# A change to a kernel

A Trainium2 kernel in raw Bass. Each change is traced through the code before it is run; then its result is given, and at the end why.

## The inputs

The reference program's inputs, by name, type and shape:

~~~text
L0_attn_a_x: float32 [1, 1024, 512]
L0_attn_a_wq_a: float32 [128, 512]
L0_attn_a_q_a_ln_w: float32 [128]
L0_attn_a_wq_b: float32 [4096, 128]
L0_attn_a_wkv_a: float32 [96, 512]
L0_attn_a_kv_a_ln_w: float32 [32]
L0_attn_a_wkv_b: float32 [6144, 32]
L0_attn_a_wo: float32 [512, 4096]
L0_attn_b_W_in: float32 [2048, 512]
L0_attn_b_conv_w: float32 [1024, 4]
L0_attn_b_conv_b: float32 [1024]
L0_attn_b_W_x: float32 [64, 1024]
L0_attn_b_W_dt: float32 [1024, 32]
L0_attn_b_b_dt: float32 [1024]
L0_attn_b_A_log: float32 [1024, 16]
L0_attn_b_D: float32 [1024]
L0_attn_b_W_out: float32 [512, 1024]
L0_ffn_W_gate: float32 [1376, 512]
L0_ffn_W_up: float32 [1376, 512]
L0_ffn_W_down: float32 [512, 1376]
~~~

## The kernel

This version passes the check below. Parts that the changes do not touch are left out, as marked.

~~~python
import math
from contextlib import ExitStack
import numpy as np
import concourse.bass as bass
from concourse import mybir
F32 = mybir.dt.float32
F32R = mybir.dt.float32r
BF16 = mybir.dt.bfloat16
ALU = mybir.AluOpType
ACT = mybir.ActivationFunctionType
AX_X = mybir.AxisListType.X
P = 128
S, DM = 1024, 512
NT = S // P
# ... lines 15 to 24 left out
FF = 1376
FT = -(-FF // P)
DI, NS, KC, RK = 1024, 16, 4, 32
DJ = DI // P
CH = 512
NCH = S // CH
TPC = CH // P
# ... lines 32 to 47 left out
        self.sem, self.base = handle, base
    def __call__(self, value):
        return self.sem, self.base + value
def layer(nc, x, wq_a, q_ln, wq_b, wkv_a, kv_ln, wkv_b, wo, w_in, conv_w, conv_b, w_x, w_dt, b_dt,
# ... lines 52 to 55 left out
    def sem(name):
        return top.enter_context(nc.semaphore(name))
    with top:
        bank = [top.enter_context(nc.psum_tensor(f"bank{i}", [P, 512], F32)) for i in range(8)]
        X = sb_in(top, "X", [P, NT, DM])
        scan_space = ExitStack()
        dA, dBu, Hs, DT, DTU = ([sb_in(scan_space, f"{n}{i}", [P, CH]) for i in range(ring)]
                                for n, ring in (("dA", 3), ("dBu", 3), ("Hs", 4), ("DT", 2), ("DTU", 2)))
        ssT = sb_in(scan_space, "ssT", [2 * (RK + 2 * NS), S])
# ... lines 65 to 67 left out
        ident = sb_in(top, "ident", [P, P])
# ... lines 69 to 86 left out
        class Norm:
# ... lines 88 to 112 left out
            def tensor_transpose(self, pe, t):
# ... lines 114 to 117 left out
                for c in range(DC):
                    last = pe.transpose(bank[i % 2][:, c * P:(c + 1) * P], Xn[i % 2][:, c * P:(c + 1) * P], ident[:])
                last.then_inc(self.psum_full.sem, 1)
            def scalar_high(self, act, t):
                i, b, cols = self.tile(t)
                act.wait_ge(*self.psum_full(i + 1))
                act.copy(self.high[:, :, cols], b).then_inc(self.high_done.sem, 1)
# ... lines 125 to 187 left out
        with nc.Block() as block:
            @block.sync
            def _(sp):
                rows = x[0].rearrange("(t p) d -> p t d", p=P)
                for i in range(4):
                    sp.dma_start(X[:, 2 * i:2 * i + 2, :], rows[:, 2 * i:2 * i + 2, :]).then_inc(ld_x, 16)
# ... lines 194 to 204 left out
            def _(pool):
                pool.memset(neghalf[:], -0.5).then_inc(const_step, 1)
                pool.memset(ident[:], 0.0).then_inc(const_step, 1)
                pool.memset(ones[:], 1.0).then_inc(consts, 1)
                pool.wait_ge(const_step, 2)
                pool.affine_select(out=ident[:], in_=ident[:], compare_op=ALU.not_equal, fill=1.0, base=0,
                                   pattern=[[-1, P]], channel_multiplier=1).then_inc(consts, 1)
                pool.wait_ge(consts, 2)
                pool.tensor_copy(identb[:], ident[:]).then_inc(consts, 1)
                pool.tensor_copy(identr[:], ident[:]).then_inc(consts, 1)
# ... lines 215 to 230 left out
            def _(pe):
                pe.wait_ge(consts, 4)
                pe.wait_ge(ld_a, 32)
                for c in range(DC):
                    if c >= 2:
                        pe.wait_ge(wa_low, c - 1)
                    pe.transpose(bank[2 + c % 2][:, 0:QR], wa_nat[:, c * P:(c + 1) * P], ident[:])
                    pe.transpose(bank[2 + c % 2][:, QR:NQW], wkva_nat[:, c * P:(c + 1) * P],
                                 ident[0:KVR + ROPE, 0:KVR + ROPE]).then_inc(wa_psum, 1)
# ... lines 240 to 258 left out
                for g in range(NG):
                    if g >= 2:
                        pe.wait_ge(wq_low, g - 1)
                    for j in range(HG):
                        h = HG * g + j
                        pe.transpose(bank[2 + g % 2][:, j * ROPE:(j + 1) * ROPE], wqb_nat[NOPE:P, h, :], ident[NOPE:P, NOPE:P])
# ... lines 265 to 269 left out
                for i in range(2):
                    for k in range(4):
                        last = pe.transpose(bank[i][:, k * P:(k + 1) * P], QAn[:, 4 * i + k, :], ident[:])
# ... lines 273 to 275 left out
                for i in range(2):
                    for k in range(4):
                        last = pe.transpose(bank[4 + i][0:QK, k * P:(k + 1) * P], KTM[:, 4 * i + k, :], ident[:])
                    last.then_inc(kt_psum, 1)
            @block.scalar
            def _(act):
                for c in range(DC):
                    act.wait_ge(wa_psum, c + 1)
                    act.copy(WaT[0][:, c, :], bank[2 + c % 2][:, 0:NQW]).then_inc(wa_high, 1)
                for t in range(NT):
                    na.scalar_high(act, t)
                for g in range(NG):
# ... lines 288 to 290 left out
                    for a in range(2):
                        act.copy(dst[:, :, 32 * a:32 * a + 32], src[:, :, a:ROPE:2])
                    act.copy(dst[:, :, ROPE:QW],
                             bank[6 + g % 2][:, 0:HG * KVR].rearrange("p (j w) -> p j w", j=HG)).then_inc(wq_high, 1)
                for i in range(2):
                    act.wait_ge(qn_psum, i + 1)
                    act.copy(QnT[0][:, i * 512:(i + 1) * 512], bank[i][:]).then_inc(qn_high, 1)
                for i in range(2):
                    act.wait_ge(kt_psum, i + 1)
                    act.copy(KTh[:, i * 512:(i + 1) * 512], bank[4 + i][0:QK, :]).then_inc(kt_high, 1)
# ... lines 301 to 366 left out
        with nc.Block() as block:
            @block.sync
            def _(sp):
                sp.dma_start(wv_nat[:], wkv_b.rearrange("(h m) r -> m h r", m=NOPE + VD)[NOPE:NOPE + VD]).then_inc(ld_kv, 16)
                rows = wo.rearrange("(c p) k -> p c k", p=P)
                for q in range(4):
                    if q >= 2:
                        sp.wait_ge(wot_psum, HQ * (q - 1))
                    sp.dma_start(wo_nat[q % 2][:], rows[:, :, q * HQ * VD:(q + 1) * HQ * VD]).then_inc(ld_wo[q], 16)
            @block.tensor
            def _(pe):
                pe.wait_ge(ld_kv, 32)
                for g in range(NG):
                    pe.wait_ge(ld_wo[g // 2], 16)
                    for j in range(HG):
# ... lines 382 to 384 left out
                        for c in range(DC):
                            last = pe.transpose(bank[h % 4][:, c * P:(c + 1) * P],
                                                wo_nat[g // 2 % 2][:, c, (h % HQ) * VD:(h % HQ + 1) * VD], ident[:])
# ... lines 388 to 396 left out
            def _(act):
                for g in range(NG):
                    for h in (HG * g + 1, HG * g + 3):
# ... lines 400 to 403 left out
                        act.copy(woT[:, g % 2, h % HG, :], bank[h % 4][:]).then_inc(wot_done, 1)
                    act.wait_ge(wvo_psum, g + 1)
                    act.copy(WVO[0][:, g, :], bank[6 + g % 2][:]).then_inc(wvo_high, 1)
# ... lines 407 to 494 left out
        with nc.Block() as block:
            @block.tensor
            def _(pe):
# ... lines 498 to 513 left out
                def transpose(n, at):
                    pe.wait_ge(rope_done, at(n + 1, NT))
                    if n >= 1:
                        pe.wait_ge(ql_done, at(n, NT))
                    for j in range(HG):
                        last = pe.transpose(bank[TB][0:QW, j * P:(j + 1) * P], Qtm[n % 2][:, j, :], ident[:])
                    last.then_inc(t_psum, 1)
                def chunk(n, c, at):
# ... lines 522 to 526 left out
                    for i, j in enumerate(heads):
                        last = pe.matmul(b[:, i * m:(i + 1) * m], qh[0:QW, j * P:(j + 1) * P], KTh[0:QW, a:a + m],
                                         start=(i == 0), stop=not diag, skip_group_check=True)
                    if diag:
                        for i in range(len(heads)):
                            last = pe.matmul(b[:, (i + 1) * m - P:(i + 1) * m], identb[:], maskqk[:],
                                             start=False, stop=True, skip_group_check=True)
# ... lines 534 to 560 left out
                def values(x, at):
# ... lines 562 to 565 left out
                    for j in range(HG):
                        last = pe.matmul(bank[OD[n % 2]][32 * j:32 * j + 32, 0:P], KTM[:, k, ROPE:QW],
                                         PT[x % NPT][:, j * P:(j + 1) * P], start=(k == 0), stop=(k == tile_of(n)),
                                         skip_group_check=True)
                    last.then_inc(pv_done, 1)
                def denominator(n, at):
# ... lines 572 to 576 left out
                    for j in range(HG):
                        last = pe.matmul(bank[OD[n % 2]][32 * j:32 * j + 32, P:2 * P], ones[:], src[:, j * P:(j + 1) * P],
                                         start=False, stop=True, skip_group_check=True)
                    last.then_inc(den_psum, 1)
                def side(kind, n, c, at):
                    if kind == "project":
                        project(n, at)
                    elif kind == "transpose":
                        transpose(n, at)
                    elif kind == "chunk":
                        chunk(n, c, at)
                    elif kind == "maxrow":
# ... lines 589 to 605 left out
            def _(dve):
# ... lines 607 to 643 left out
                def side(kind, n, c, at):
                    if kind == "project":
                        rope(n, at)
                    elif kind == "transpose":
                        low_part(n, at)
                    elif kind == "chunk":
                        maxima(n, c, at)
                    elif kind == "denominator":
# ... lines 652 to 689 left out
            def _(act):
                def high_part(n, at):
                    act.wait_ge(t_psum, at(n + 1, NT))
                    act.copy(QT[n % 4][0][0:QW, :], bank[TB][0:QW, :]).then_inc(qh_done, 1)
                def copy_max_row(n, at):
                    act.wait_ge(mrow_psum, at(n + 1, NT))
                    act.copy(QT[n % 4][0][QW:QK, :], bank[TB][QW:QK, :]).then_inc(mrow_done, 1)
                def probabilities(x, at):
# ... lines 698 to 705 left out
                    act.activation(PT[x % NPT][:], bank[ST[x % 3]][:], ACT.Exp, scale=SOFTMAX_SCALE).then_inc(p_done, 1)
                def side(kind, n, at):
                    if kind == "transpose":
                        high_part(n, at)
                    elif kind == "maxrow":
# ... lines 711 to 722 left out
        class FeedForward:
            PIECES = ((0, 2), (2, 5), (5, 8), (8, FT))
            def __init__(self, mem, tag):
                self.SG = [sb_in(mem, f"SG{i}_{tag}", [P, CH]) for i in range(2)]
                self.H = [sb_in(mem, f"H{i}_{tag}", [P, CH]) for i in range(2)]
# ... lines 728 to 746 left out
            def run(self, norm):
                PIECES, SG, H, Wg, Wu, Wd, HT = self.PIECES, self.SG, self.H, self.Wg, self.Wu, self.Wd, self.HT
                rows = [min(P, FF - f * P) for f in range(FT)]
                piece = [next(p for p, (a, b) in enumerate(PIECES) if f < b) for f in range(FT)]
                w_psum, w_high, w_low = (again(n, 3 * FT) for n in ("w_psum", "w_high", "w_low"))
                gate_psum, up_psum, silu_done, h_done, h_high, h_low = (
                    again(n, NCH * FT) for n in ("gate_psum", "up_psum", "silu_done", "h_done", "h_high", "h_low"))
# ... lines 754 to 756 left out
                def weight(f, m, hl):
                    r, b = rows[f], bank[(3 * f + m) % 2]
# ... lines 759 to 761 left out
                with nc.Block() as block:
# ... lines 763 to 774 left out
                    def _(pe):
                        def transpose(f, m):
                            if f >= FT:
                                return
                            i, r, p = 3 * f + m, rows[f], piece[f]
                            b, nat, k = bank[i % 2], self.nat[p % 2], f - PIECES[p][0]
                            if k == 0 and m == 0:
                                pe.wait_ge(*self.ld[p](self.loads[p]))
                            if i >= 2:
                                pe.wait_ge(*w_low(i - 1))
                            for c in range(DC):
                                if m < 2:
                                    last = pe.transpose(b[:, c * P:c * P + r], nat[m][0:r, k, c * P:(c + 1) * P],
                                                        ident[0:r, 0:r])
                                else:
                                    last = pe.transpose(b[0:r, c * P:(c + 1) * P], nat[2][:, c, k * P:k * P + r], ident[:])
                            last.then_inc(w_psum.sem, 1)
                        def product(f, ch, W, m, out, full):
                            r = rows[f]
                            tk = slice(ch * CH, (ch + 1) * CH)
                            for c in range(DC):
                                last = three_products(pe, out[0:r, :], [w[:, c, 0:r] for w in W[f % 2]],
                                                      [x[:, c, tk] for x in XnT], c == 0, c == DC - 1)
                            last.then_inc(full.sem, 1)
                        def down(p, t):
# ... lines 800 to 803 left out
                            for f in range(a, b):
                                last = three_products(pe, bank[6 + i % 2][:], [h[0:rows[f], t * P:(t + 1) * P] for h in HT[f % 4]],
                                                      [w[0:rows[f], :] for w in Wd[f % 5]], f == a, f == b - 1)
# ... lines 807 to 809 left out
                        for f in range(FT):
                            for ch in range(NCH):
                                n = NCH * f + ch
                                if ch == 0:
# ... lines 814 to 817 left out
                                product(f, ch, Wg, 0, bank[2 + n % 2], gate_psum)
                                transpose(f + 1, 1 + ch)
                                if n >= 2:
                                    pe.wait_ge(*h_done(n - 1))
                                product(f, ch, Wu, 1, bank[4 + n % 2], up_psum)
                            p = down_after(f)
                            if p is not None:
                                pe.wait_ge(*w_low(3 * PIECES[p][1]))
                                pe.wait_ge(*h_low(NCH * PIECES[p][1]))
# ... lines 827 to 829 left out
                        for t in range(NT):
                            if t % TPC == 0:
                                pe.wait_ge(*h_low(NCH * (FT - 1) + t // TPC + 1))
# ... lines 833 to 839 left out
                    def _(act):
                        def high(f, m):
                            if f < FT:
                                act.wait_ge(*w_psum(3 * f + m + 1))
                                dst, src = weight(f, m, 0)
                                act.copy(dst, src).then_inc(w_high.sem, 1)
                        def silu(n):
                            r = rows[n // NCH]
# ... lines 848 to 851 left out
                        def hidden_high(n):
                            f, ch = divmod(n, NCH)
                            act.wait_ge(*h_done(n + 1))
                            act.copy(HT[f % 4][0][0:rows[f], ch * CH:(ch + 1) * CH], H[n % 2][0:rows[f], :]).then_inc(h_high.sem, 1)
# ... lines 856 to 871 left out
                    def _(pool):
                        for n in range(NCH * FT):
                            f, ch = divmod(n, NCH)
                            pool.wait_ge(*h_high(n + 1))
                            cols = slice(ch * CH, (ch + 1) * CH)
                            pool.tensor_tensor(HT[f % 4][1][0:rows[f], cols], H[n % 2][0:rows[f], :],
                                               HT[f % 4][0][0:rows[f], cols].bitcast(F32), ALU.subtract).then_inc(h_low.sem, 1)
# ... lines 879 to 882 left out
                    def _(dve):
# ... lines 884 to 888 left out
                        def hidden(n):
                            r = rows[n // NCH]
# ... lines 891 to 930 left out
        with nc.Block() as block:
# ... lines 932 to 936 left out
            def _(act):
                for t in range(NT + 3):
                    if t < NT:
                        if t >= 2:
                            act.wait_ge(attn_psum, t - 1)
                        act.copy(OTs[t % 2][0][:], ot[:, :, t * P:(t + 1) * P]).then_inc(ot_high, 1)
# ... lines 943 to 988 left out
                @block.tensor
                def _(pe):
                    ready = 0
                    for i, t in enumerate(tiles):
                        if i >= 2:
                            pe.wait_ge(*added(i - 1))
                        for k in range(n):
                            last = pe.matmul(bank[2 + i % 2][:], lhs(k, t), rhs(k), start=(k == 0), stop=(k == n - 1))
                        last.then_inc(psum_full.sem, 1)
                        if norm is not None:
                            until = min(ready + 2, done) if ready < done else done + i - 1
                            for u in range(ready, until):
                                norm.tensor_transpose(pe, u)
                            ready = max(ready, until)
                    if norm is not None:
                        for u in range(ready, NT):
                            norm.tensor_transpose(pe, u)
                @block.vector
                def _(dve):
                    if norm is not None:
                        for t in range(done):
                            norm.vector_step(dve, t)
                    for i, t in enumerate(tiles):
                        dve.wait_ge(*psum_full(i + 1))
                        dve.tensor_tensor(X[:, t, :], bank[2 + i % 2][:], X[:, t, :], ALU.add).then_inc(added.sem, 1)
                        if norm is not None:
                            dve.wait_ge(*added(i + 1))
                            norm.vector_step(dve, t)
                    if norm is not None:
                        for t in range(NT, NT + 3):
                            norm.vector_step(dve, t)
                @block.gpsimd
                def _(pool):
                    if norm is not None:
                        for t in range(NT):
                            norm.pool_rstd(pool, t)
                @block.scalar
                def _(act):
                    if norm is not None:
                        for t in range(NT):
                            norm.scalar_high(act, t)
        ssm = ExitStack()
        XS = sb_in(ssm, "XS", [P, DJ, S])
        WoutT = sb_in(ssm, "WoutT", [P, DJ, DM])
        G = sb_in(ssm, "G", [P, DJ, S])
        WxT = sb_in(ssm, "WxT", [P, DJ, RK + 2 * NS])
        WdtT = sb_in(ssm, "WdtT", [RK, DI])
        convw = sb_in(ssm, "convw", [P, DJ, KC])
        convb = sb_in(ssm, "convb", [P, DJ])
        bdt = sb_in(ssm, "bdt", [P, DJ])
        dsk = sb_in(ssm, "dsk", [P, DJ])
        Aneg = sb_in(ssm, "Aneg", [P, DJ, NS])
        state = sb_in(ssm, "state", [P, DJ, NS])
        inp = ExitStack()
        WinT = [[[sb_in(inp, f"WinT{w}{k}{i}", [P, DC, P], F32R) for i in "hl"] for k in range(2)] for w in "xg"]
        win_nat = [sb_in(inp, f"win_nat{i}", [P, 2, DM]) for i in range(3)]
        wout_nat = [sb_in(inp, f"wout_nat{i}", [P, DC, P]) for i in range(3)]
        XP = [sb_in(inp, f"XP{i}", [P, KC - 1 + S]) for i in range(2)]
        acc = [sb_in(inp, f"acc{i}", [P, S]) for i in range(2)]
        wx_nat = sb_in(inp, "wx_nat", [RK + 2 * NS, DI])
        wdt_nat = sb_in(inp, "wdt_nat", [P, DJ, RK])
        inp.close()
        ld_in = [sem(f"ld_in{i}") for i in range(DJ)]
        ld_s, ld_v = sem("ld_s"), sem("ld_v")
        in_psum, in_high, in_low, small_psum, small_done = (sem("in_psum"), sem("in_high"), sem("in_low"),
# ... lines 1054 to 1063 stand in the diff
                rows_in = w_in.rearrange("(w j p) d -> j p w d", p=P, w=2)
                cols_out = w_out.rearrange("(c p) (j q) -> j p c q", p=P, q=P)
# ... lines 1066 to 1072 stand in the diff
                        sp.dma_start(convw[:], conv_w.rearrange("(j p) k -> p j k", p=P)).then_inc(ld_v, 16)
                        sp.dma_start(Aneg[:], a_log.rearrange("(j p) n -> p j n", p=P)).then_inc(ld_v, 16)
# ... lines 1075 to 1081 stand in the diff
            def _(pe):
                def transpose(j, w):
                    if j >= DJ:
                        return
                    i = 2 * j + w
                    pe.wait_ge(ld_in[j], 32)
                    if i >= 2:
                        pe.wait_ge(in_low, i - 1)
                    for c in range(DC):
                        last = pe.transpose(bank[i % 2][:, c * P:(c + 1) * P], win_nat[j % 3][:, w, c * P:(c + 1) * P], ident[:])
# ... lines 1092 to 1100 stand in the diff
                            last = pe.transpose(b[:, j * W3:(j + 1) * W3], wx_nat[:, j * P:(j + 1) * P], ident[0:W3, 0:W3])
                    elif i < DJ:
                        for c in range(DC):
                            last = pe.transpose(b[:, c * P:(c + 1) * P], wout_nat[i % 3][:, c, :], ident[:])
                    else:
# ... lines 1106 to 1111 stand in the diff
                        pe.wait_ge((xp_done, g_done)[w], n - 1)
                    for c in range(DC):
                        last = three_products(pe, bank[2 + 2 * w + n % 2][:], [m[:, c, :] for m in WinT[w][j % 2]],
                                              [m[:, c, ch * CH:(ch + 1) * CH] for m in XnT], c == 0, c == DC - 1)
                    last.then_inc((xp_psum, g_psum)[w], 1)
                transpose(0, 0)
                transpose(0, 1)
                for j in range(DJ):
                    transpose(j + 1, 0)
                    pe.wait_ge(in_low, 2 * j + 2)
# ... lines 1122 to 1132 stand in the diff
                    if j < DJ:
                        i = 2 * j + w
                        act.wait_ge(in_psum, i + 1)
# ... lines 1136 to 1142 stand in the diff
                        act.copy(WxT[:].rearrange("p j w -> p (j w)"), b[:]).then_inc(small_done, 1)
                    else:
                        m = i - DJ - 1
                        act.copy(WdtT[:, m * 512:(m + 1) * 512], b[0:RK, :]).then_inc(small_done, 1)
                def conv_silu(j):
                    act.wait_ge(conv_done, j + 1)
                    act.activation(XS[:, j, :], acc[j % 2][:], ACT.Silu, bias=convb[:, j:j + 1]).then_inc(xs_done, 1)
                high(0, 0)
                high(0, 1)
                act.wait_ge(a_clamped, 1)
                act.activation(Aneg[:], Aneg[:], ACT.Exp).then_inc(a_step, 1)
                act.wait_ge(a_step, 1)
                act.mul(Aneg[:], Aneg[:], -1.0).then_inc(a_step, 1)
                for j in range(DJ):
                    high(j + 1, 0)
                    if j >= 2:
                        act.wait_ge(conv_done, j - 1)
                    for ch in range(NCH):
                        n = NCH * j + ch
                        act.wait_ge(xp_psum, n + 1)
# ... lines 1163 to 1176 stand in the diff
            def _(pool):
                for i in range(2):
                    pool.memset(XP[i][:, 0:KC - 1], 0.0).then_inc(zero_done, 1)
                pool.memset(state[:], 0.0).then_inc(zero_done, 1)
            @block.vector
            def _(dve):
                def low(j, w):
                    if j < DJ:
                        i = 2 * j + w
                        high, low_ = WinT[w][j % 2]
                        dve.wait_ge(in_high, i + 1)
                        dve.tensor_tensor(low_[:], bank[i % 2][:].rearrange("p (c n) -> p c n", c=DC), high[:].bitcast(F32),
                                          ALU.subtract).then_inc(in_low, 1)
                low(0, 0)
                low(0, 1)
                dve.wait_ge(ld_v, 80)
                dve.tensor_scalar(Aneg[:], Aneg[:], A_LOG_MAX, None, ALU.min).then_inc(a_clamped, 1)
                dve.wait_ge(zero_done, 2)
                for j in range(DJ):
                    low(j + 1, 0)
                    low(j + 1, 1)
                    dve.wait_ge(xp_done, NCH * (j + 1))
                    if j >= 2:
                        dve.wait_ge(xs_done, j - 1)
                    a = acc[j % 2][:]
                    dve.tensor_scalar(a, XP[j % 2][:, KC - 1:], convw[:, j, KC - 1:KC], None, ALU.mult).then_inc(conv_step, 1)
                    for k in range(KC - 1):
                        dve.wait_ge(conv_step, 3 * j + k + 1)
                        dve.scalar_tensor_tensor(a, XP[j % 2][:, k:k + S], convw[:, j, k:k + 1], a, ALU.mult,
                                                 ALU.add).then_inc(conv_done if k == KC - 2 else conv_step, 1)
        mem = ExitStack()
        BC = sb_in(mem, "BC", [P, 2 * NS, CH])
        ss = sb_in(mem, "ss", [2 * W3, CH], F32R)
        pick = sb_in(mem, "pick", [2 * W3, W3], F32R)
        diag = [WxT[:].rearrange("p j w -> p (j w)")[:, i * P:(i + 1) * P] for i in range(2)]
        m3 = sb_in(mem, "m3", [P, 3, NT])
        r3 = sb_in(mem, "r3", [P, 3, NT])
        v3 = sb_in(mem, "v3", [P, 3, NT])
        nh3 = sb_in(mem, "nh3", [P, 3, NT])
        mem.close()
        SS, SSq = (x_[:].rearrange("p (k w) -> p k w", k=NT) for x_ in dA[0:2])
# ... lines 1218 to 1224 stand in the diff
                                                                              "dtu_done"))
        diag_done, y_done = sem("diag_done"), sem("y_done")
# ... lines 1227 to 1235 stand in the diff
            return i // (DJ * NS) * NS + i % NS + 1
        with nc.Block() as block:
            @block.tensor
            def _(pe):
                def delta(jj):
                    if jj >= 2:
                        pe.wait_ge(z_read, 2 * (jj - 1))
                    j = jj % DJ
                    pe.matmul(bank[4 + jj % 2][:], WdtT[:, j * P:(j + 1) * P], ssT[0:RK, tokens(jj)], start=True,
                              stop=True).then_inc(z_psum, 1)
                def rows(r):
                    if r:
                        pe.wait_ge(b_done, r)
                        pe.wait_ge(c_done, r)
                    if r == NS:
                        pe.wait_ge(ss_low, 2)
                    for k in range(2):
# ... lines 1253 to 1269 stand in the diff
                    rows(r)
# ... lines 1271 to 1289 stand in the diff
                        if m == 0:
                            pe.wait_ge(y_done, DJ)
                        if j == 0 and t >= 2:
                            pe.wait_ge(out_added, t - 1)
                        last = pe.matmul(bank[6 + t % 2][:], XS[:, j, t * P:(t + 1) * P], WoutT[:, j, :], start=(j == 0),
                                         stop=(j == DJ - 1))
                        if j == DJ - 1:
# ... lines 1297 to 1313 stand in the diff
                    act.wait_ge(bc_psum, r + 1)
# ... lines 1315 to 1324 stand in the diff
                    jj, n = divmod(i, NS)
                    if 3 <= i < DJ * NS + 3:
                        act.wait_ge(scan_done, i - 2)
                        act.copy(state[:, (i - 3) // NS, (i - 3) % NS:(i - 3) % NS + 1], Hs[(i - 3) % 4][:, CH - 1:CH]).then_inc(st_copied, 1)
                    if i < NJ * NS:
                        if n == 0:
                            act.wait_ge(dt_done, jj + 1)
# ... lines 1332 to 1350 stand in the diff
                pool.tensor_tensor(pick[:], ident[:, 0:W3], ident[:, W3:], ALU.add).then_inc(pick_done, 1)
                pool.wait_ge(sx_ms, 3)
                for i, (a, b) in enumerate(GROUPS):
                    pool.tensor_scalar(v3[:, i, :], m3[:, i, :], 1.0 / (b - a), 1e-6, ALU.mult, ALU.add).then_inc(sx_eps, 1)
                pool.wait_ge(sx_eps, 3)
                pool.wait_ge(nh3_set, 1)
                pool.tensor_tensor(r3[:], v3[:], nh3[:], ALU.pow).then_inc(sx_r, 1)
                def skip(jj):
                    if jj >= 2:
                        pool.wait_ge(y_acc, NS * (jj - 1))
                    pool.tensor_tensor(diag[jj % 2], ident[:], dsk[:, jj % DJ:jj % DJ + 1].to_broadcast([P, P]),
                                       ALU.mult).then_inc(diag_done, 1)
                def delta_u(jj):
                    pool.wait_ge(dt_done, jj + 1)
                    if jj >= 2:
                        pool.wait_ge(db_done, NS * (jj - 1))
                    pool.tensor_tensor(DTU[jj % 2][:], DT[jj % 2][:], XS[:, jj % DJ, tokens(jj)], ALU.mult).then_inc(dtu_done, 1)
                pool.wait_ge(sx_psum, 1)
                skip(0)
                delta_u(0)
                for i in range(NJ * NS):
                    jj, n = divmod(i, NS)
                    if n == 0:
                        pool.wait_ge(dtu_done, jj + 1)
                    if jj % DJ == 0:
                        pool.wait_ge(b_done, rows_made(i))
                    if i >= 3:
                        pool.wait_ge(scan_done, i - 2)
                    pool.tensor_tensor(dBu[i % 3][:], DTU[jj % 2][:], BC[:, n, :], ALU.mult).then_inc(db_done, 1)
                    if jj + 1 < NJ:
                        if n == 8:
                            skip(jj + 1)
                        if n == 13:
                            delta_u(jj + 1)
# ... lines 1385 to 1391 stand in the diff
                for i, (a, b) in enumerate(GROUPS):
                    dve.tensor_reduce(m3[:, i, :], SSq[:, :, a:b], AX_X, ALU.add).then_inc(sx_ms, 1)
                dve.wait_ge(sx_r, 1)
                for i, (a, b) in enumerate(GROUPS):
                    for o in (0, W3):
                        dve.tensor_tensor(twice[:, :, o + a:o + b], SS[:, :, a:b],
                                          r3[:, i, :].unsqueeze(2).to_broadcast([P, NT, b - a]), ALU.mult).then_inc(sx_n, 1)
                def low(ch):
                    dve.wait_ge(ss_high, ch + 1)
                    dve.tensor_tensor(ss[W3:, :], ssT[W3:, ch * CH:(ch + 1) * CH], ss[W3:, :].bitcast(F32),
                                       ALU.subtract).then_inc(ss_low, 1)
                def delta(jj):
                    dve.wait_ge(l_done, jj + 1)
                    if jj >= 2:
                        dve.wait_ge(da_done, NS * (jj - 1))
                        dve.wait_ge(dtu_done, jj - 1)
                    dve.tensor_tensor(DT[jj % 2][:], R, E, ALU.add).then_inc(dt_done, 1)
                def weigh(i):
                    dve.wait_ge(scan_done, i + 1)
                    if i < DJ * NS:
                        dve.wait_ge(st_copied, i + 1)
                    if i // NS % DJ == 0:
                        dve.wait_ge(c_done, rows_made(i))
                    h = Hs[i % 4][:]
                    dve.tensor_tensor(h, h, BC[:, NS + i % NS, :], ALU.mult).then_inc(hc_done, 1)
                def gate(jj):
                    dve.wait_ge(y_acc, NS * (jj + 1))
                    dve.tensor_tensor(XS[:, jj % DJ, tokens(jj)], bank[jj % 2][:], G[:, jj % DJ, tokens(jj)],
                                      ALU.mult).then_inc(y_done, 1)
                low(0)
                delta(0)
                for r in range(FIRST):
                    dve.wait_ge(bc_psum, r + 1)
                    dve.tensor_copy(BC[:, NS + r, :], bank[3][:]).then_inc(c_done, 1)
                for i in range(NJ * NS):
                    jj, n = divmod(i, NS)
                    if n == 11 and jj + 1 < NJ:
                        delta(jj + 1)
                    dve.wait_ge(da_done, i + 1)
                    dve.wait_ge(db_done, i + 1)
                    if i >= 4:
                        dve.wait_ge(y_acc, i - 3)
                    first = jj < DJ
                    if i == DJ * NS:
                        dve.wait_ge(st_copied, DJ * NS)
                    dve.tensor_tensor_scan(Hs[i % 4][:], dA[i % 3][:], dBu[i % 3][:],
                                           0.0 if first else state[:, jj % DJ, n:n + 1], ALU.mult, ALU.add).then_inc(scan_done, 1)
                    if i >= 2:
                        weigh(i - 2)
                    if i == SWITCH - NS + 2:
                        low(1)
                    if n == 4 and jj:
                        gate(jj - 1)
                    m = i - OUT0 - 2 * DJ - 2
                    if m >= 0 and m % (2 * DJ) == 0 and m // (2 * DJ) < TPC:
                        t = m // (2 * DJ)
                        dve.wait_ge(out_psum, t + 1)
                        dve.tensor_tensor(X[:, t, :], bank[6 + t % 2][:], X[:, t, :], ALU.add).then_inc(out_added, 1)
                weigh(NJ * NS - 2)
                weigh(NJ * NS - 1)
                gate(NJ - 1)
        ssm.close()
        ffn2 = ExitStack()
        f2 = FeedForward(ffn2, "f2")
# ... lines 1456 to 1459 left out
        project_onto_x("ssm", lambda j, t: XS[:, j, t * P:(t + 1) * P], lambda j: WoutT[:, j, :], DJ,
                       range(TPC, NT), Norm(), load_first)
# ... lines 1462 to 1477 left out
~~~

## The check

Each version is built for the chip and then run in the instruction-level simulator with its race detector on. The run must end, and the outputs must be finite and agree with the reference within bounds. A version can fail by a data race, a semaphore race, a deadlock, NaN or inf, wrong values, a read of memory that it has not written, or a refusal by the build. The simulator fills memory that was never written with NaN and refuses most reads of bytes that still belong to an earlier tile. The race detector takes semaphore waits and drains, with what follows from them, as order. Queue order serves between TensorE's matmuls and transposes, except in the row-tile case below; on another engine it does not order a compute instruction's write after an earlier compute instruction's read, whatever the distance. It also counts as data races, when nothing orders them, two engines on one PSUM bank and 32-partition quadrant, reads included; two matmuls from different row tiles of one tiling mode into one bank and quadrant; and two Pool instructions in which different Q7 cores both read or both write the same 16 partitions, the cores being counted from each operand's start partition. A wait on an engine's compute instruction covers its earlier compute instructions. Most reads of SBUF or PSUM bytes last written under another tensor's name are refused, padding included.

## Change 1, to the kernel above

~~~diff
--- before.py
+++ after.py
@@ -1054,10 +1054,10 @@
                                                             sem("small_psum"), sem("small_done"))
         xp_psum, xp_done, conv_step, conv_done, xs_done = (sem("xp_psum"), sem("xp_done"), sem("conv_step"),
                                                            sem("conv_done"), sem("xs_done"))
-        g_psum, g_done = sem("g_psum"), sem("g_done")
+        g_psum, g_done, sx_psum = sem("g_psum"), sem("g_done"), sem("sx_psum")
         a_clamped, a_step, zero_done = sem("a_clamped"), sem("a_step"), sem("zero_done")
         W3 = RK + 2 * NS
-        SMALL = [0, 1, 2, 3, 4, 5, DJ, 6, DJ + 1, 7, DJ + 2]
+        SMALL = [DJ, 0, 1, 2, 3, 4, 5, 6, DJ + 1, 7, DJ + 2]
         with nc.Block() as block:
             @block.sync
             def _(sp):
@@ -1066,7 +1066,7 @@
                 for j in range(DJ):
                     if j >= 3:
                         sp.wait_ge(in_psum, 2 * (j - 2))
-                        sp.wait_ge(small_psum, j - 2)
+                        sp.wait_ge(small_psum, SMALL.index(j - 3) + 1)
                     sp.dma_start(win_nat[j % 3][:], rows_in[j]).then_inc(ld_in[j], 16)
                     sp.dma_start(wout_nat[j % 3][:], cols_out[j]).then_inc(ld_in[j], 16)
                     if j == 0:
@@ -1075,7 +1075,7 @@
                         with nc.allow_non_contiguous_dma(reason="one value to a partition"):
                             for dst, src in ((convb, conv_b), (bdt, b_dt), (dsk, d_skip)):
                                 sp.dma_start(dst[:], src.rearrange("(j p) -> p j", p=P)).then_inc(ld_v, 16)
-                    if j == 1:
+                    if j == 0:
                         sp.dma_start(wx_nat[:], w_x).then_inc(ld_s, 16)
                         sp.dma_start(wdt_nat[:], w_dt.rearrange("(j p) r -> p j r", p=P)).then_inc(ld_s, 16)
             @block.tensor
@@ -1092,9 +1092,9 @@
                     last.then_inc(in_psum, 1)
                 def small(i):
                     k = SMALL.index(i)
-                    if k >= 2:
-                        pe.wait_ge(small_done, k - 1)
-                    b = bank[6 + k % 2]
+                    if k:
+                        pe.wait_ge(small_done, k)
+                    b = bank[6]
                     if i == DJ:
                         pe.wait_ge(ld_s, 32)
                         for j in range(DJ):
@@ -1106,6 +1106,15 @@
                         for k in range(4):
                             last = pe.transpose(b[0:RK, k * P:(k + 1) * P], wdt_nat[:, 4 * (i - DJ - 1) + k, :], ident[:])
                     last.then_inc(small_psum, 1)
+                def mix(j):
+                    pe.wait_ge(xs_done, j + 1)
+                    if j == 0:
+                        pe.wait_ge(small_done, 1)
+                    for t in range(NT):
+                        last = pe.matmul(bank[7][:, t * W3:(t + 1) * W3], XS[:, j, t * P:(t + 1) * P], WxT[:, j, :],
+                                         start=(j == 0 and t == 0), stop=(j == DJ - 1), skip_group_check=True)
+                    if j == DJ - 1:
+                        last.then_inc(sx_psum, 1)
                 def product(j, ch, w):
                     n = NCH * j + ch
                     if n >= 2:
@@ -1122,11 +1131,17 @@
                     product(j, 0, 0)
                     transpose(j + 1, 1)
                     product(j, 1, 0)
+                    if j == 0:
+                        small(DJ)
+                    product(j, 0, 1)
                     small(j)
-                    product(j, 0, 1)
                     product(j, 1, 1)
-                    if j >= DJ - 3:
+                    if j >= DJ - 2:
                         small(j + 3)
+                    if j >= 2:
+                        mix(j - 2)
+                mix(DJ - 2)
+                mix(DJ - 1)
             @block.scalar
             def _(act):
                 def high(j, w):
@@ -1136,7 +1151,7 @@
                         act.copy(WinT[w][j % 2][0][:], bank[i % 2][:].rearrange("p (c n) -> p c n", c=DC)).then_inc(in_high, 1)
                 def small(i):
                     act.wait_ge(small_psum, SMALL.index(i) + 1)
-                    b = bank[6 + SMALL.index(i) % 2]
+                    b = bank[6]
                     if i < DJ:
                         act.copy(WoutT[:, i, :], b[:]).then_inc(small_done, 1)
                     elif i == DJ:
@@ -1163,14 +1178,16 @@
                         act.copy(XP[j % 2][:, KC - 1 + ch * CH:KC - 1 + (ch + 1) * CH], bank[2 + n % 2][:]).then_inc(xp_done, 1)
                         if ch == 0:
                             high(j + 1, 1)
-                    small(j)
                     if j:
                         conv_silu(j - 1)
+                    if j == 0:
+                        small(DJ)
+                    small(j)
                     for ch in range(NCH):
                         n = NCH * j + ch
                         act.wait_ge(g_psum, n + 1)
                         act.activation(G[:, j, ch * CH:(ch + 1) * CH], bank[4 + n % 2][:], ACT.Silu).then_inc(g_done, 1)
-                    if j >= DJ - 3:
+                    if j >= DJ - 2:
                         small(j + 3)
                 conv_silu(DJ - 1)
             @block.gpsimd
@@ -1218,7 +1235,7 @@
         twice = BC[:, 0:2, :].rearrange("p a n -> p (a n)").rearrange("p (t c) -> p t c", t=NT)
         E, R = (x_[:] for x_ in Xn)
         GROUPS = ((0, RK), (RK, RK + NS), (RK + NS, W3))
-        sx_psum, sx_step, sx_ms, sx_eps, sx_r, sx_n = (sem(n) for n in ("sx_psum", "sx_step", "sx_ms", "sx_eps", "sx_r", "sx_n"))
+        sx_step, sx_ms, sx_eps, sx_r, sx_n = (sem(n) for n in ("sx_step", "sx_ms", "sx_eps", "sx_r", "sx_n"))
         st_psum, st_done, ss_high, ss_low, nh3_set, pick_done = sem("st_psum"), sem("st_done"), sem("ss_high"), sem("ss_low"), sem("nh3_set"), sem("pick_done")
         bc_psum, b_done, c_done = sem("bc_psum"), sem("b_done"), sem("c_done")
         z_psum, z_read, e_step, l_done, dt_done, dtu_done = (sem(n) for n in ("z_psum", "z_read", "e_step", "l_done", "dt_done",
@@ -1227,9 +1244,11 @@
         da_done, db_done, scan_done, hc_done, y_acc, st_copied = (sem(n) for n in ("da_done", "db_done", "scan_done", "hc_done",
                                                                                    "y_acc", "st_copied"))
         out_psum, out_added = sem("out_psum"), sem("out_added")
-        NJ, FIRST, LAG = NCH * DJ, 8, 6
+        NJ, FIRST, LAG = NCH * DJ, 12, 6
         SWITCH = (DJ - 1) * NS
         OUT0 = DJ * NS + 8
+        SOFTPLUS = (4, 6, 8, 10)
+        made_at = {r: 2 * (r - FIRST) for r in range(FIRST, NS)} | {NS + r: SWITCH + (3 * r + 1) // 2 for r in range(NS)}
         def tokens(jj):
             return slice(jj // DJ * CH, (jj // DJ + 1) * CH)
         def rows_made(i):
@@ -1253,17 +1272,13 @@
                         c = RK + k * NS + r % NS
                         last = pe.matmul(bank[2 + k][:], pick[:, c:c + 1].to_broadcast([2 * W3, P]), ss[:], start=True, stop=True)
                     last.then_inc(bc_psum, 1)
-                for t in range(NT):
-                    for j in range(DJ):
-                        last = pe.matmul(bank[0][:, t * W3:(t + 1) * W3], XS[:, j, t * P:(t + 1) * P], WxT[:, j, :],
-                                         start=(j == 0), stop=(j == DJ - 1))
-                last.then_inc(sx_psum, 1)
                 pe.wait_ge(sx_n, 6)
                 for t in range(NT):
-                    last = pe.transpose(bank[6 + t // TPC][:, t % TPC * P:(t % TPC + 1) * P], twice[:, t], ident[:])
+                    last = pe.transpose(bank[t // TPC][:, t % TPC * P:(t % TPC + 1) * P], twice[:, t], ident[:])
                 last.then_inc(st_psum, 1)
                 pe.wait_ge(st_done, 2)
                 delta(0)
+                delta(1)
                 pe.wait_ge(ss_low, 1)
                 pe.wait_ge(pick_done, 1)
                 for r in range(FIRST):
@@ -1271,19 +1286,17 @@
                 for i in range(NJ * NS):
                     jj, n = divmod(i, NS)
                     y = bank[jj % 2]
-                    if i < NS - FIRST:
-                        rows(FIRST + i)
                     if n == 0:
                         pe.wait_ge(diag_done, jj + 1)
                         if jj >= 2:
                             pe.wait_ge(y_done, jj - 1)
                         pe.matmul(y[:], diag[jj % 2], XS[:, jj % DJ, tokens(jj)], start=True, stop=False)
-                    if n == 1 and jj + 1 < NJ:
-                        delta(jj + 1)
+                    if n == 12 and jj + 2 < NJ:
+                        delta(jj + 2)
                     pe.wait_ge(hc_done, i + 1)
                     pe.matmul(y[:], ident[:], Hs[i % 4][:], start=False, stop=(n == NS - 1)).then_inc(y_acc, 1)
-                    if SWITCH <= i < SWITCH + NS:
-                        rows(NS + i - SWITCH)
+                    for r in (r for r in made_at if made_at[r] == i):
+                        rows(r)
                     m, odd = divmod(i - OUT0, 2)
                     if 0 <= m < TPC * DJ and not odd:
                         t, j = divmod(m, DJ)
@@ -1297,17 +1310,21 @@
                             last.then_inc(out_psum, 1)
             @block.scalar
             def _(act):
-                def softplus(jj):
-                    act.wait_ge(z_psum, jj + 1)
-                    if jj:
-                        act.wait_ge(dt_done, jj)
+                def softplus(jj, part):
                     b, bias = bank[4 + jj % 2][:], bdt[:, jj % DJ:jj % DJ + 1]
-                    act.activation(E, b, ACT.Abs, bias=bias).then_inc(z_read, 1)
-                    act.activation(R, b, ACT.Relu, bias=bias).then_inc(z_read, 1)
-                    act.wait_ge(z_read, 2 * jj + 2)
-                    act.activation(E, E, ACT.Exp, scale=-1.0).then_inc(e_step, 1)
-                    act.wait_ge(e_step, jj + 1)
-                    act.activation(E, E, ACT.Ln, bias=1.0).then_inc(l_done, 1)
+                    if part == 0:
+                        act.wait_ge(z_psum, jj + 1)
+                        if jj:
+                            act.wait_ge(dt_done, jj)
+                        act.activation(E, b, ACT.Abs, bias=bias).then_inc(z_read, 1)
+                    elif part == 1:
+                        act.activation(R, b, ACT.Relu, bias=bias).then_inc(z_read, 1)
+                    elif part == 2:
+                        act.wait_ge(z_read, 2 * jj + 2)
+                        act.activation(E, E, ACT.Exp, scale=-1.0).then_inc(e_step, 1)
+                    else:
+                        act.wait_ge(e_step, jj + 1)
+                        act.activation(E, E, ACT.Ln, bias=1.0).then_inc(l_done, 1)
                 def high(ch):
                     act.copy(ss[:], ssT[:, ch * CH:(ch + 1) * CH]).then_inc(ss_high, 1)
                 def row(r, k):
@@ -1315,10 +1332,11 @@
                     act.copy(BC[:, k * NS + r % NS, :], bank[2 + k][:]).then_inc((b_done, c_done)[k], 1)
                 for ch in range(NCH):
                     act.wait_ge(st_psum, 1)
-                    act.copy(ssT[:, ch * CH:(ch + 1) * CH], bank[6 + ch][:]).then_inc(st_done, 1)
+                    act.copy(ssT[:, ch * CH:(ch + 1) * CH], bank[ch][:]).then_inc(st_done, 1)
                 act.wait_ge(st_done, 1)
                 high(0)
-                softplus(0)
+                for part in range(4):
+                    softplus(0, part)
                 for r in range(FIRST):
                     row(r, 0)
                 for i in range(NJ * NS + 4):
@@ -1332,19 +1350,14 @@
                         if i >= 3:
                             act.wait_ge(scan_done, i - 2)
                         act.activation(dA[i % 3][:], DT[jj % 2][:], ACT.Exp, scale=Aneg[:, jj % DJ, n:n + 1]).then_inc(da_done, 1)
-                    r = i - LAG + FIRST
-                    if FIRST <= r < NS:
-                        row(r, 0)
-                        row(r, 1)
-                    r = i - LAG - SWITCH + NS
-                    if NS <= r < 2 * NS:
-                        row(r, 0)
-                        row(r, 1)
+                    for k in (1, 0):
+                        for r in (r for r in made_at if made_at[r] == i - LAG - k):
+                            row(r, k)
                     if i == SWITCH - NS:
                         act.wait_ge(b_done, NS)
                         high(1)
-                    if n == 6 and jj + 1 < NJ:
-                        softplus(jj + 1)
+                    if n in SOFTPLUS and jj + 1 < NJ:
+                        softplus(jj + 1, SOFTPLUS.index(n))
             @block.gpsimd
             def _(pool):
                 pool.memset(nh3[:], -0.5).then_inc(nh3_set, 1)
@@ -1385,7 +1398,7 @@
             @block.vector
             def _(dve):
                 dve.wait_ge(sx_psum, 1)
-                dve.tensor_copy(SS.rearrange("p k w -> p (k w)"), bank[0][:]).then_inc(sx_step, 1)
+                dve.tensor_copy(SS.rearrange("p k w -> p (k w)"), bank[7][:]).then_inc(sx_step, 1)
                 dve.wait_ge(sx_step, 1)
                 dve.tensor_tensor(SSq, SS, SS, ALU.mult).then_inc(sx_step, 1)
                 dve.wait_ge(sx_step, 2)
~~~

### Trace

**1. Hunks in order.**
- Semaphores: `sx_psum` is created with `g_psum`. `SMALL` now starts with DJ (8).
- sync: the `wout_nat[j % 3]` reload waits on `SMALL.index(j - 3) + 1`. `wx_nat` and `wdt_nat` load at j == 0.
- PE `small`: bank 6 only, with wait `small_done` k.
- PE `mix(j)`: new, accumulates in bank 7 over the j loop.
- PE and ACT loops: `small` and `conv_silu` are reordered, and the tail calls start at DJ-2.
- Scan block constants: FIRST = 12, `SOFTPLUS`, `made_at`.
- PE: the bank 0 product is gone, `twice` transposes go to banks 0 and 1, `delta` runs two ahead, and `rows` follow `made_at`.
- ACT: `softplus` in four parts, ssT copied from banks 0/1, `row` k=1 one trip after k=0.
- DVE: SS is copied from bank 7.

**2. Order of `small`.** `SMALL` = [8,0,1,2,3,4,5,6,9,7,10]. PE issues 8,0 at j=0, then 1 to 5, then 6,9 at j=6 and 7,10 at j=7. ACT calls the same order. With one bank, could PE overwrite bank 6 before ACT has read it? `pe.wait_ge(small_done, k)` covers every earlier copy. First trip: PE `small(0)` needs `small_done` 1, and ACT runs `small(DJ)` before `small(0)`. At j=6, `small(9)` has k=8 and ACT's eighth copy is `small(6)`. No cycle.

**3. Reloads.** j=3 waits `small_psum` 2, which is `small(0)`; j=7 waits 6, which is `small(4)`. Each is the last reader of its `wout_nat` slot. The `in_psum` wait for `win_nat` is unchanged. `small(DJ)` waits `ld_s` 32, the full count of both DMAs.

**4. `mix` operands.** XS[:, j] is written by `conv_silu(j)`, covered by `xs_done` j+1. WxT comes from the first `small` copy, covered by `small_done` 1. Could `mix(j-2)` hang at the end of trip j? It needs `xs_done` j-1, raised in ACT trip j-1, whose G work depends on PE products of trip j-1. `mix(6)` needs ACT trip 7, and `mix(7)` needs the trailing `conv_silu(7)`. ACT waits for nothing from `mix`.

**5. Written bits in bank 7.** Eight column ranges of 64 fill 512 columns. Only j=0, t=0 has start=True. Do t=1..7 at j=0 add onto stale data? The Trainium skill's PSUM page says `first_mm` clears the bits of the whole bank on the written quadrants, here all four. The seven others therefore overwrite, and j ≥ 1 adds. No other start touches bank 7, since `small` left it. The sums are right.

**6. Start of the scan block.** DVE waits `sx_psum` 1, raised by the last `mix` matmul, then reads bank 7. Pool rewrites WxT through `diag` only after the same wait. PE waits `sx_n` 6 before the transposes, so removing the product removes no operand wait. Banks 0/1 are read by ACT into ssT; PE waits `st_done` 2 before the first y matmul writes bank 0. Bank 7's next write is in the output product at i ≥ 136, after `sx_n`, which is downstream of the SS copy.

**7. `delta` two ahead.** delta(0) and delta(1) use banks 4 and 5. delta(jj+2) at n=12 waits `z_read` 2(jj+1), both readers of softplus(jj), issued one jj earlier at n=4 and 6. softplus(jj+1, 0) at n=4 needs `z_psum` jj+2, from PE position 16jj-4, or from the prologue for jj=0. The last, delta(15), is issued in jj=13.

**8. Softplus parts.** Part 0 waits `dt_done` jj before E is overwritten, and R follows it on ACT, so both of DVE's reads have completed. Exp waits `z_read` 2jj+2 and Ln waits `e_step` jj+1. Part 3 is at n=10; DVE `delta` at n=11 waits `l_done`. ACT trip 16jj+10 needs `scan_done` 16jj+8, already reached.

**9. Rows in the first chunk.** `made_at` gives r=12..15 at PE i=0,2,4,6, so ACT k=0 runs at 6,8,10,12 and k=1 at 7,9,11,13. Pool needs row 12 at i=12 and row 15 at i=15; `weigh(15)` is in DVE trip 17. Can PE stall for ever? rows(15) at i=6 needs `c_done` 15, ACT trip 11, hence `scan_done` 9; scan(8) needs `y_acc` 5, and PE has already issued 7. `c_done` has two producers, but ACT's 13th increment follows `bc_psum` 13, which PE issues after `c_done` 12, so no count can be mixed.

**10. Rows in the second chunk.** Positions are 112,114,115,117,118,...,124,126,127,...,133,135. Tight case: rows(24) at 124 needs row(23,1), made at 123, in ACT trip 130, the same trip as row(24,0). `for k in (1, 0)` puts the release first. DVE scan(128) meanwhile needs `st_copied` 128, and that copy stands at the head of ACT trip 130, before its rows. It also needs `y_acc` 125, issued by PE before rows(24). rows(25) at 126 needs ACT trip 131 and `scan_done` 129, which scan(128) gives. `gate(7)` in DVE trip 132 then finds PE past 127. Last: row 31 is at ACT 141 and 142, Pool needs it at 143.

**11. Overwriting BC.** For r=16+n, ACT k=0 comes in trip 118+(3n+1)//2 after `scan_done` i-2, so scan i-3 ≥ 115+n has run and Pool's read at 112+n is behind its `db_done` wait. For k=1, trip 119+(3n+1)//2: scan i-3 follows weigh(i-6), at least 113+(3n+1)//2, past weigh(112+n). Both readers are finished.

**12. ss and banks 2/3.** `high(1)` at 96 waits `b_done` 16, after rows(15) read ss. rows(16) waits `ss_low` 2. Each `rows(r)` waits `b_done` r and `c_done` r, covering both bank readers.

**13. Forecast.** No fault emerges. The riskiest access is the bank 7 accumulation, closed by `start=(j == 0 and t == 0)` with the whole-bank clear. The riskiest wait is rows(24), closed by `for k in (1, 0)`. No allocation grows, and the operand kinds stay as before. The version is expected to pass.

Verdict before the run: it passes the check (chance of passing: 88 in 100).

### Result

The version passed the check.

## Why change 1 passed

A near version deadlocked:

~~~text
DeadlockException: Deadlock detected!
simulate(): machine quiescent with 33 timeline(s) still parked — deadlock:
  core 0 I-10467: parked on SemWait { wait: SyncWait { sync_type: semaphore, id: 236, ant_name: Some("scan_done"), wait_mode: sem_ge_imm, wait_value: Some(121), wait_reg: None }, receive_overhead_ns: 35 }
  core 0 I-11730: parked on SemWait { wait: SyncWait { sync_type: semaphore, id: 238, ant_name: Some("y_acc"), wait_mode: sem_ge_imm, wait_value: Some(117), wait_reg: None }, receive_overhead_ns: 7 }
[cut]
~~~

From that version to this one:

~~~diff
--- before.py
+++ after.py
@@ -1351,5 +1351,5 @@
                             act.wait_ge(scan_done, i - 2)
                         act.activation(dA[i % 3][:], DT[jj % 2][:], ACT.Exp, scale=Aneg[:, jj % DJ, n:n + 1]).then_inc(da_done, 1)
-                    for k in range(2):
+                    for k in (1, 0):
                         for r in (r for r in made_at if made_at[r] == i - LAG - k):
                             row(r, k)
~~~

The riskiest place is the order of `row` calls in an ACT trip. `made_at` puts r=17 at 114 and r=18 at 115, so with LAG = 6 both `row(17, 1)` (114+7) and `row(18, 0)` (115+6) fall in ACT trip 121. PE's `rows(18)` first does `pe.wait_ge(c_done, r)`, which needs the increment of `row(17, 1)`. `row(18, 0)` does `act.wait_ge(bc_psum, r + 1)`, which needs `rows(18)`. `for k in (1, 0)` issues the release first. This cycle follows from the code alone.

In the near version `for k in range(2)` put `row(18, 0)` first, so ACT would wait for `bc_psum` 19 and PE for `c_done` 18. The message fits. PE issues `y_acc` 116 at i=115, just before `rows(18)`, and stops. DVE trip 120 needs `y_acc` 117 (i-3), the printed wait. With 120 scans done, Pool at i=123 needs `scan_done` 121 (i-2), the other printed wait, likely Pool's. The ACT and PE waits themselves are in the cut part. The loop order is the only difference between the two versions. In the first chunk `made_at` steps by 2, so no such trip occurs there.

The trace in hindsight. The forecast was right. Step 10 decided it: it saw that the release and the next wait share an ACT trip and quoted the loop that orders them. It worked the case rows(24) in trip 130; the first such pair is rows(18) in trip 121, where the near version likely stopped, by the same mechanism. The run settles for the simulator the doubts on bank 7's single start (step 5), the two-ahead `delta` (step 7) and the overwriting of BC (step 11). A run of this version on the chip: not run. No second fault was named.

To carry over. When production is re-spaced so that one in-order engine both frees the buffers of row r-1 and waits for row r in a single trip, list the trips where the two coincide and check that the release is issued before the wait.
